# A change to a kernel

A Trainium2 kernel in raw Bass. Each change is traced through the code before it is run; then its result is given, and at the end why.

## The inputs

From the reference program:

~~~python
kernel_name = 'mk_flamingo_gated_d1_seqx_r8_348f5e'
~~~

The reference program's inputs, by name, type and shape:

~~~text
x: float32 [8, 128, 256]
ctx_2048: float32 [8, 128, 256]
g_xattn: float32 [1]
g_ffn: float32 [1]
L0_xattn_ssm_kernel: float32 [16, 256]
L0_xattn_D: float32 [16]
L0_ffn_router_w: float32 [256, 8]
L0_ffn_router_b: float32 [8]
L0_ffn_expert_w: float32 [8, 256, 256]
L0_ffn_expert_b: float32 [8, 256]
L0_ffn_out_w: float32 [256, 256]
L0_ffn_out_b: float32 [256]
~~~

## The kernel

This version passes the check below.

~~~python
from contextlib import ExitStack
import concourse.bass as bass
from concourse import mybir
F32 = mybir.dt.float32
F32R = mybir.dt.float32r
U32 = mybir.dt.uint32
ALU = mybir.AluOpType
ACT = mybir.ActivationFunctionType
P = 128
HD = 8
HB = HD // 2
EPS = 1e-5
RING = 4
SLOTS = 8
RAW = 4
LOADS = 4
SUMS = (17, 18, 19, 20)
ZTS = (26, 27, 28, 29)
WREL = (14, 17, 20, 23)
HALVED = (4, 5, 6, 7)
WARM_UP = (14, 0)
LATE_SUMS = (2, 4, 5, 7)
LATE_ZTS = (9, 10, 11, 12)
MIXED = (15, 17, 19, 21, 23, 26, 29)
TOEP = ((0, 2), (2, 2), (4, 4), (8, 4), (12, 4))
XSTD, X1STD = 15, 29
DVE_EVERY = 4
def flamingo_kernel(nc, x, ctx_in, g_xattn, g_ffn, ssm_kernel, ssm_d, router_w, router_b, expert_w, expert_b,
                    out_w, out_b, out):
    B, S, L = x.shape
    H = ssm_kernel.shape[0]
    E = expert_w.shape[0]
    C = L // P
    G = 2
    BG = B // G
    CB = C * BG
    NP = HD * HD - HB * HB
    NPU = HB * HD
    BL = B // LOADS
    EP = E // 2
    assert S == P and H * HD == P and L == C * P and C == 2 and E * 4 * L * 4 <= 16 * 2048
    with ExitStack() as stack:
        def sb(name, shape, dt=F32):
            return stack.enter_context(nc.sbuf_tensor(name, shape, dt))
        def sem(name):
            return stack.enter_context(nc.semaphore(name))
        x_t = sb("x_t", [P, B * L])
        ctx_t = sb("ctx_t", [P, B * L])
        q_t = sb("q_t", [P, B * L])
        ctxT_t = sb("ctxT_t", [P, G * CB * P])
        qT_t = sb("qT_t", [P, G * CB * P])
        kv_t = sb("kv_t", [P, SLOTS * CB * NP])
        toep_t = sb("toep_t", [P, H * L])
        zq_t = sb("zq_t", [P, G * CB * HD * P])
        w_hi_t = sb("w_hi_t", [P, C * E * L], F32R)
        w_lo_t = sb("w_lo_t", [P, C * E * L], F32R)
        zT_hi_t = sb("zT_hi_t", [P, B * C * P], F32R)
        zT_lo_t = sb("zT_lo_t", [P, B * C * P], F32R)
        wlast_t = sb("wlast_t", [P, E * L])
        mix_t = sb("mix_t", [P, BG * L])
        mixT_hi_t = sb("mixT_hi_t", [P, C * P], F32R)
        mixT_lo_t = sb("mixT_lo_t", [P, C * P], F32R)
        ow_hi_t = sb("ow_hi_t", [P, C * L], F32R)
        ow_lo_t = sb("ow_lo_t", [P, C * L], F32R)
        ow_t = sb("ow_t", [P, C * L])
        obias = sb("obias", [P, L])
        rw_t = sb("rw_t", [P, C * E])
        rwlast = sb("rwlast", [P, E])
        rw_hi = sb("rw_hi", [P, C * E], F32R)
        rw_lo = sb("rw_lo", [P, C * E], F32R)
        ident = sb("ident", [P, P])
        dcol = sb("dcol", [H, 1])
        gains = sb("gains", [P, 2])
        tgains = sb("tgains", [P, 2])
        halfg = sb("halfg", [P, 2])
        neghalf = sb("neghalf", [P, BG])
        stats = sb("stats", [P, B * 6])
        mv = sb("mv", [P, 2 * B * 2])
        vareps = sb("vareps", [P, 2 * B])
        rstd = sb("rstd", [P, 2 * B])
        qscale = sb("qscale", [P, B])
        lgT_sb = sb("lgT_sb", [E, BG * P])
        lg = sb("lg", [P, BG * E])
        top = sb("top", [P, BG * 8])
        topi = sb("topi", [P, BG * 8], U32)
        topf = sb("topf", [P, BG * 2])
        gap = sb("gap", [P, BG])
        tgap = sb("tgap", [P, BG])
        gate2 = sb("gate2", [P, 2 * BG])
        eids = sb("eids", [P, E])
        hit = sb("hit", [P, 2 * BG * E])
        gates_t = sb("gates_t", [P, B * E])
        scratch = nc.dram_tensor("kpad_dram", [H, L + P], F32, kind="Internal").ap()
        xv = x_t[:, :].rearrange("p (b l) -> p b l", b=B)
        cv = ctx_t[:, :].rearrange("p (b l) -> p b l", b=B)
        qv = q_t[:, :].rearrange("p (b l) -> p b l", b=B)
        ctxT = ctxT_t[:, :].rearrange("p (g c b n) -> p g c b n", g=G, c=C, b=BG)
        qT = qT_t[:, :].rearrange("p (g c b n) -> p g c b n", g=G, c=C, b=BG)
        ctxTm = ctxT_t[:, :].rearrange("p (g a n) -> p g a n", g=G, a=CB)
        qTm = qT_t[:, :].rearrange("p (g a n) -> p g a n", g=G, a=CB)
        kv = kv_t[:, :].rearrange("p (s a n) -> p s a n", s=SLOTS, a=CB)
        toep = toep_t[:, :].rearrange("p (h l) -> p h l", h=H)
        zq = zq_t[:, :].rearrange("p (g a i n) -> p g a i n", g=G, a=CB, i=HD)
        w_hi = w_hi_t[:, :].rearrange("p (c e n) -> p c e n", c=C, e=E)
        w_lo = w_lo_t[:, :].rearrange("p (c e n) -> p c e n", c=C, e=E)
        zT_hi = zT_hi_t[:, :].rearrange("p (b c n) -> p b c n", b=B, c=C)
        zT_lo = zT_lo_t[:, :].rearrange("p (b c n) -> p b c n", b=B, c=C)
        raw = ctx_t[:, :].rearrange("p (r c n) -> p r c n", r=RAW, c=C)
        wlast = wlast_t[:, :].rearrange("p (e n) -> p e n", e=E)
        mix = mix_t[:, :].rearrange("p (s n) -> p s n", s=BG)
        taps, kpad = mix_t[0:H, 0:L], mix_t[0:H, L:2 * L + P]
        mixT_hi = mixT_hi_t[:, :].rearrange("p (c n) -> p c n", c=C)
        mixT_lo = mixT_lo_t[:, :].rearrange("p (c n) -> p c n", c=C)
        ow_hi = ow_hi_t[:, :].rearrange("p (c n) -> p c n", c=C)
        ow_lo = ow_lo_t[:, :].rearrange("p (c n) -> p c n", c=C)
        rw = rw_t[:, :].rearrange("p (c n) -> p c n", c=C)
        lgv = lg[:, :].rearrange("p (b e) -> p b e", b=BG)
        topv = top[:, :].rearrange("p (b e) -> p b e", b=BG)
        topiv = topi[:, :].rearrange("p (b e) -> p b e", b=BG)
        topfv = topf[:, :].rearrange("p (b k) -> p b k", b=BG)
        hitv = hit[:, :].rearrange("p (k b e) -> p k b e", k=2, b=BG)
        gates = gates_t[:, :].rearrange("p (b e) -> p b e", b=B)
        mvv = mv[:, :].rearrange("p (b k) -> p b k", k=2)
        ring = [stack.enter_context(nc.psum_tensor(f"ring{i}", [P, 512], F32)) for i in range(RING)]
        red = [stack.enter_context(nc.psum_tensor(f"red{i}", [P, 512], F32)) for i in range(2)]
        zbank = stack.enter_context(nc.psum_tensor("zbank", [P, 512], F32))
        obank = stack.enter_context(nc.psum_tensor("obank", [P, 512], F32))
        zbanks = (zbank, red[1])
        s_kin, s_scr, s_gin, s_rin, s_ob = sem("s_kin"), sem("s_scr"), sem("s_gin"), sem("s_rin"), sem("s_ob")
        s_ctx = [sem(f"s_ctxin{i}") for i in range(LOADS)]
        s_x = [sem(f"s_xin{i}") for i in range(LOADS)]
        s_toep = [sem(f"s_toep{i}") for i in range(len(TOEP))]
        s_wlast, s_ow = sem("s_wlast"), sem("s_ow")
        s_raw = [sem(f"s_raw{i}") for i in range(E)]
        s_wb = [sem(f"s_wb{i}") for i in range(E)]
        s_rb, s_out = sem("s_rb"), sem("s_out")
        s_zero, s_ident, s_const, s_kv = sem("s_zero"), sem("s_ident"), sem("s_const"), sem("s_kv")
        s_kvd = sem("s_kvd")
        s_half_p = sem("s_half_p")
        s_rstd, s_wrel, s_rrel, s_one, s_xb = sem("s_rstd"), sem("s_wrel"), sem("s_rrel"), sem("s_one"), sem("s_xb")
        s_cT, s_qTp, s_conv, s_sum, s_zTp = sem("s_cT"), sem("s_qTp"), sem("s_conv"), sem("s_sum"), sem("s_zTp")
        s_lgT, s_lgp, s_exp, s_mixp, s_proj = sem("s_lgT"), sem("s_lgp"), sem("s_exp"), sem("s_mixp"), sem("s_proj")
        s_owhi = sem("s_owhi")
        s_tg, s_cTe, s_qTe, s_zhi, s_whi = sem("s_tg"), sem("s_cTe"), sem("s_qTe"), sem("s_zhi"), sem("s_whi")
        s_lgTe, s_lg, s_tgap, s_gelu, s_mixT = sem("s_lgTe"), sem("s_lg"), sem("s_tgap"), sem("s_gelu"), sem("s_mixT")
        s_kd, s_half, s_st, s_mv, s_ve, s_qs, s_q = (sem("s_kd"), sem("s_half"), sem("s_st"), sem("s_mv"),
                                                     sem("s_ve"), sem("s_qs"), sem("s_q"))
        s_zq, s_x1, s_z, s_zlo, s_wlo, s_rhl = (sem("s_zq"), sem("s_x1"), sem("s_z"), sem("s_zlo"), sem("s_wlo"),
                                                sem("s_rhl"))
        s_max, s_idx, s_gap, s_g, s_hit, s_gates = (sem("s_max"), sem("s_idx"), sem("s_gap"), sem("s_g"),
                                                    sem("s_hit"), sem("s_gates"))
        s_mix, s_y, s_mlo, s_owlo = sem("s_mix"), sem("s_y"), sem("s_mlo"), sem("s_owlo")
        block = stack.enter_context(nc.Block())
        BLOCKS = [(b, k) for k in range(EP) for b in range(BG)] + [(b, k) for b in range(BG, B) for k in range(EP)]
        def added(b, k):
            return 2 * BLOCKS.index((b, k)) + 2
        def rows(src, b0, n):
            return src[b0:b0 + n].rearrange("b s l -> s b l")
        def load(eng, dst, src, done, i):
            eng.dma_start(dst[:, BL * i:BL * (i + 1), :], rows(src, BL * i, BL)).then_inc(done[i], 16)
        def everywhere(src, offset, n):
            return bass.AP(src.tensor, offset, [[0, P], [1, n]])
        def backwards(tensor, width, offset):
            return bass.AP(tensor, offset + P - 1, [[width, P], [P, C], [-1, P]])
        def raw_weights(sp, e):
            if e >= RAW:
                sp.wait_ge(s_whi, e - RAW + 1)
                sp.wait_ge(s_wlo, e - RAW + 1)
            sp.dma_start(raw[:, e % RAW], expert_w[e].rearrange("(c p) n -> p c n", c=C)).then_inc(s_raw[e], 16)
        def raw_bias(sp, e):
            sp.wait_ge(s_raw[e], 16)
            sp.dma_start(raw[P - 1:P, e % RAW, 1, :], expert_b[e:e + 1, :]).then_inc(s_wb[e], 16)
        @block.sync
        def _(sp):
            sp.dma_start(taps[:, :], ssm_kernel).then_inc(s_kin, 16)
            sp.dma_start(dcol[:, :], ssm_d.rearrange("(h a) -> h a", a=1)).then_inc(s_kin, 16)
            sp.wait_ge(s_kd, 1)
            sp.wait_ge(s_const, 1)
            sp.dma_start(scratch, kpad[:, :]).then_inc(s_scr, 16)
            sp.wait_ge(s_scr, 16)
            for i, (h, n) in enumerate(TOEP):
                src = bass.AP(scratch.tensor, h * (P + L), [[1, P], [P + L, n], [1, L]])
                sp.dma_start(toep[:, h:h + n, :], src).then_inc(s_toep[i], 16)
            for i in range(2, LOADS):
                load(sp, xv, x, s_x, i)
            sp.dma_start(wlast, bass.AP(expert_w.tensor, (L - 1) * L, [[0, P], [L * L, E], [1, L]])).then_inc(s_wlast, 16)
            sp.dma_start(rw_t[:, :].rearrange("p (c n) -> p c n", c=C),
                         router_w.rearrange("(c p) n -> p c n", c=C)).then_inc(s_rin, 16)
            sp.dma_start(rwlast[:, :], everywhere(router_w, (L - 1) * E, E)).then_inc(s_rin, 16)
            sp.dma_start(obias[:, :], everywhere(out_b, 0, L)).then_inc(s_ob, 16)
            sp.dma_start(ow_t[:, :].rearrange("p (c n) -> p c n", c=C), out_w.rearrange("(c p) n -> p c n", c=C)).then_inc(s_ow, 16)
            sp.wait_ge(s_rin, 32)
            sp.dma_start(rw_t[P - 1:P, E:2 * E], router_b.rearrange("(a n) -> a n", a=1)).then_inc(s_rb, 16)
            sp.wait_ge(s_cT, B // BL)
            for e in range(RAW):
                raw_weights(sp, e)
            for e in range(RAW):
                raw_bias(sp, e)
            raw_weights(sp, RAW)
            for e in range(RAW + 1, E):
                raw_weights(sp, e)
                raw_bias(sp, e - 1)
            raw_bias(sp, E - 1)
            for b in range(B):
                sp.wait_ge(s_y, b + 1)
                sp.dma_start(out[b], xv[:, b, :]).then_inc(s_out, 16)
            sp.wait_ge(s_out, 16 * B)
        def by_vector(n):
            return n % DVE_EVERY == 0
        def products(eng, n, done):
            g, h = divmod(n, H)
            if n % H < DVE_EVERY:
                eng.wait_ge(s_cTe, (g + 1) * (BG // BL))
            if n >= SLOTS:
                eng.wait_ge(s_conv, n - SLOTS + 1)
            head = ctxTm[:, g, :, HD * h:HD * (h + 1)]
            lower = head[:, :, 0:HB]
            upper = head[:, :, HB:HD]
            dst = kv[:, n % SLOTS]
            eng.tensor_tensor(dst[:, :, 0:NPU].rearrange("p a (i j) -> p a i j", i=HB),
                               lower.unsqueeze(3).to_broadcast([P, CB, HB, HD]),
                               head.unsqueeze(2).to_broadcast([P, CB, HB, HD]), ALU.mult)
            eng.tensor_tensor(dst[:, :, NPU:NP].rearrange("p a (i j) -> p a i j", i=HB),
                               upper.unsqueeze(3).to_broadcast([P, CB, HB, HB]),
                               upper.unsqueeze(2).to_broadcast([P, CB, HB, HB]), ALU.mult).then_inc(done, 1)
        def halve_sum(eng, b, done):
            terms = zq[:, b // BG, :, :, :].rearrange("p (c b) i n -> p c b (i n)", c=C)[:, :, b % BG, :]
            eng.tensor_tensor(terms[:, :, 0:HB * P], terms[:, :, 0:HB * P], terms[:, :, HB * P:HD * P],
                              ALU.add).then_inc(done, 1)
        def inverse_std(pool, n):
            pool.wait_ge(s_ve, n + 1)
            pool.tensor_tensor(rstd[:, BG * n:BG * (n + 1)], vareps[:, BG * n:BG * (n + 1)], neghalf[:, :],
                               ALU.pow).then_inc(s_rstd, 1)
        def relative(eng, e, done):
            if e == 0:
                eng.wait_ge(s_wlast, 16)
            eng.wait_ge(s_wb[e], 16)
            r = e % RAW
            eng.tensor_tensor(raw[:, r, 0, :], raw[:, r, 0, :], wlast[:, e, :], ALU.subtract)
            eng.tensor_tensor(raw[0:P - 1, r, 1, :], raw[0:P - 1, r, 1, :], wlast[0:P - 1, e, :],
                              ALU.subtract).then_inc(done, 1)
        @block.gpsimd
        def _(pool):
            pool.memset(kpad[:, L:L + P], 0.0).then_inc(s_const, 1)
            pool.memset(ident[:, :], 0.0).then_inc(s_zero, 1)
            pool.wait_ge(s_zero, 1)
            pool.affine_select(out=ident[:, :], in_=ident[:, :], compare_op=ALU.not_equal, fill=1.0, base=0,
                               pattern=[[-1, P]], channel_multiplier=1).then_inc(s_ident, 1)
            pool.memset(neghalf[:, :], -0.5).then_inc(s_zero, 1)
            pool.iota(eids[:, :], pattern=[[1, E]], base=0, channel_multiplier=0,
                      allow_small_or_imprecise_dtypes=True).then_inc(s_const, 1)
            pool.wait_ge(s_zero, 2)
            for n in range(2 * H):
                if not by_vector(n):
                    products(pool, n, s_kv)
                if n == 1:
                    inverse_std(pool, 0)
                if n == XSTD:
                    inverse_std(pool, 1)
                if n == 13:
                    pool.wait_ge(s_rb, 16)
                    pool.tensor_tensor(rw[:, 0], rw[:, 0], rwlast[:, :], ALU.subtract)
                    pool.tensor_tensor(rw[0:P - 1, 1], rw[0:P - 1, 1], rwlast[0:P - 1, :],
                                       ALU.subtract).then_inc(s_rrel, 1)
                if n in WREL:
                    relative(pool, WREL.index(n), s_wrel)
                if n == ZTS[0] - 1:
                    pool.wait_ge(s_qTp, LOADS)
                    pool.memset(qv[:, :, L - 1:L], 1.0).then_inc(s_one, 1)
                if n == X1STD:
                    inverse_std(pool, 2)
            for e in range(len(WREL), E):
                relative(pool, e, s_wrel)
            pool.wait_ge(s_zq, 2 * H)
            for b in HALVED:
                halve_sum(pool, b, s_half_p)
            inverse_std(pool, 3)
            for b in range(B):
                if b == 0:
                    pool.wait_ge(s_half, 3)
                pool.wait_ge(s_z, b + 1)
                pool.tensor_tensor(xv[:, b, :], xv[:, b, :], obias[:, :], ALU.add).then_inc(s_xb, 1)
        @block.scalar
        def _(act):
            act.preload_act_table(ACT.Gelu_apprx_tanh)
            for i in range(2):
                load(act, cv, ctx_in, s_ctx, i)
            for i in range(2):
                load(act, xv, x, s_x, i)
            for i in range(2, LOADS):
                load(act, cv, ctx_in, s_ctx, i)
            act.dma_start(gains[:, 0:1], everywhere(g_xattn, 0, 1)).then_inc(s_gin, 16)
            act.dma_start(gains[:, 1:2], everywhere(g_ffn, 0, 1)).then_inc(s_gin, 16)
            def evacuate(dst, banks, ready, done, i):
                act.wait_ge(ready, i + 1)
                g, k = divmod(i, BG // BL)
                act.activation(dst[:, g, :, BL * k:BL * (k + 1), :].rearrange("p c b n -> p c (b n)"),
                               banks[i % 2][:, :].rearrange("p (c n) -> p c n", c=C), ACT.Copy).then_inc(done, 1)
            def split_weights(e):
                act.wait_ge(s_wrel, e + 1)
                act.activation(w_hi[:, :, e, :], raw[:, e % RAW], ACT.Copy).then_inc(s_whi, 1)
            def projection_high():
                act.wait_ge(s_ow, 16)
                act.activation(ow_hi_t[:, :], ow_t[:, :], ACT.Copy).then_inc(s_owhi, 1)
            def z_high(b):
                act.wait_ge(s_zTp, b + 1)
                act.activation(zT_hi[:, b].rearrange("p c n -> p (c n)"), zbanks[b % 2][:, 0:L], ACT.Copy).then_inc(s_zhi, 1)
            def route(g):
                act.wait_ge(s_lgT, g + 1)
                act.activation(lgT_sb[:, :], red[0][0:E, :], ACT.Copy).then_inc(s_lgTe, 1)
            def route_columns(g):
                act.wait_ge(s_lgp, g + 1)
                if g:
                    act.wait_ge(s_gates, g)
                act.activation(lg[:, :], red[1][:, 0:BG * E], ACT.Copy).then_inc(s_lg, 1)
            def route_gap(g):
                act.wait_ge(s_gap, g + 1)
                act.activation(tgap[:, :], gap[:, :], ACT.Tanh, scale=0.5).then_inc(s_tgap, 1)
            def activate(n):
                act.wait_ge(s_exp, n + 1)
                act.activation(ring[n % RING][:, :], ring[n % RING][:, :], ACT.Gelu_apprx_tanh).then_inc(s_gelu, 1)
            def mixed(b):
                act.wait_ge(s_mixp, b + 1)
                if b:
                    act.wait_ge(s_proj, b)
                act.activation(mixT_hi_t[:, :], obank[:, 0:C * P], ACT.Copy).then_inc(s_mixT, 1)
            for i in range(LOADS):
                evacuate(ctxT, red, s_cT, s_cTe, i)
            act.wait_ge(s_gin, 32)
            act.activation(tgains[:, :], gains[:, :], ACT.Tanh).then_inc(s_tg, 1)
            for i in range(2):
                evacuate(qT, (zbank, obank), s_qTp, s_qTe, i)
            for i in range(2, LOADS):
                evacuate(qT, (zbank, obank), s_qTp, s_qTe, i)
            for e in range(len(WREL)):
                split_weights(e)
            for b in range(BG):
                z_high(b)
            route(0)
            route_columns(0)
            route_gap(0)
            for j, (b, k) in enumerate(BLOCKS):
                activate(j)
                if len(WREL) + j < E:
                    split_weights(len(WREL) + j)
                if j == E - len(WREL):
                    projection_high()
                if j in LATE_ZTS:
                    z_high(BG + LATE_ZTS.index(j))
                if j == LATE_ZTS[-1] + 1:
                    route(1)
                if j == LATE_ZTS[-1] + 2:
                    route_columns(1)
                if j == LATE_ZTS[-1] + 3:
                    route_gap(1)
                if j in MIXED:
                    mixed(MIXED.index(j))
            mixed(B - 1)
        @block.tensor
        def _(pe):
            pe.wait_ge(s_ident, 1)
            def warm_up(n):
                for _ in range(n):
                    pe.transpose(ring[RING - 1][:, 0:P], ident[:, :], ident[:, :])
            def transposed(src, banks, produced, i):
                for c in range(C):
                    for b in range(BL):
                        last = pe.transpose(banks[i % 2][:, P * (BL * c + b):P * (BL * c + b + 1)],
                                            src[:, BL * i + b, P * c:P * (c + 1)], ident[:, :])
                last.then_inc(produced, 1)
            def context(i):
                pe.wait_ge(s_ctx[i], 16)
                if i >= 2:
                    pe.wait_ge(s_cTe, i - 1)
                transposed(cv, red, s_cT, i)
            def queries(i):
                pe.wait_ge(s_q, BL * (i + 1))
                if i >= 2:
                    pe.wait_ge(s_qTe, i - 1)
                transposed(qv, (zbank, obank), s_qTp, i)
            def ring_free(n):
                last = n - RING
                if last >= 2 * H:
                    pe.wait_ge(s_mix, 2 * (last - 2 * H + 1))
                elif last >= 0:
                    pe.wait_ge(s_zq, last + 1)
            def convolve(n):
                g, h = divmod(n, H)
                for i, (first, _) in enumerate(TOEP):
                    if n == first:
                        pe.wait_ge(s_toep[i], 16)
                if by_vector(n):
                    pe.wait_ge(s_kvd, n // DVE_EVERY + 1)
                else:
                    pe.wait_ge(s_kv, n - n // DVE_EVERY)
                ring_free(n)
                half = BG * NP
                y = ring[n % RING]
                src = kv[:, n % SLOTS].rearrange("p (c b) n -> p c (b n)", c=C)
                within, before = toep[:, h, P:2 * P], toep[:, h, 0:P]
                pe.matmul(y[:, 0:half], within, src[:, 0], start=True, stop=True)
                pe.matmul(y[:, half:2 * half], before, src[:, 0], start=True, stop=False)
                pe.matmul(y[:, half:2 * half], within, src[:, 1], start=False, stop=True).then_inc(s_conv, 1)
            def sum_channels(b):
                g = b // BG
                if b % BG == 0:
                    pe.wait_ge(s_zq, (g + 1) * H)
                if b >= 2:
                    pe.wait_ge(s_x1, b - 1)
                if b == BG:
                    pe.wait_ge(s_lgTe, 1)
                if b == BG + 1:
                    pe.wait_ge(s_lg, 1)
                n = HD
                if b in HALVED:
                    pe.wait_ge(s_half_p, HALVED.index(b) + 1)
                    n = HB
                for c in range(C):
                    for i in range(n):
                        last = pe.matmul(red[b % 2][:, P * c:P * (c + 1)], zq[:, g, BG * c + b % BG, i, :], ident[:, :],
                                         is_transpose=True, start=(i == 0), stop=(i == n - 1))
                last.then_inc(s_sum, 1)
            def z_transposed(b):
                pe.wait_ge(s_z, b + 1)
                if b >= 2:
                    pe.wait_ge(s_zlo, b - 1)
                for c in range(C):
                    last = pe.transpose(zbanks[b % 2][:, P * c:P * (c + 1)], qv[:, b, P * c:P * (c + 1)], ident[:, :])
                last.then_inc(s_zTp, 1)
            def route_logits(g):
                pe.wait_ge(s_rhl, 2)
                pe.wait_ge(s_zlo, BG * (g + 1))
                pe.wait_ge(s_x1, BG * (g + 1))
                own = slice(BG * g, BG * (g + 1))
                for c in range(C):
                    for n, (w, z) in enumerate(((rw_hi, zT_hi), (rw_hi, zT_lo), (rw_lo, zT_hi))):
                        last = pe.matmul(red[0][0:E, :], w[:, E * c:E * (c + 1)], z[:, own, c, :],
                                         start=(c == 0 and n == 0), stop=(c == C - 1 and n == 2))
                last.then_inc(s_lgT, 1)
            def route_rows(g):
                pe.wait_ge(s_lgTe, g + 1)
                for b in range(BG):
                    last = pe.transpose(red[1][:, E * b:E * (b + 1)], lgT_sb[:, P * b:P * (b + 1)], ident[0:E, 0:E])
                last.then_inc(s_lgp, 1)
            def experts(n, b, k):
                ring_free(2 * H + n)
                h = ring[n % RING]
                if b == 0:
                    pe.wait_ge(s_wlo, 2 * k + 2)
                for c in range(C):
                    hi, lo = zT_hi[:, b, c, :], zT_lo[:, b, c, :]
                    whi = w_hi[:, c, 2 * k:2 * k + 2, :].rearrange("p e n -> p (e n)")
                    wlo = w_lo[:, c, 2 * k:2 * k + 2, :].rearrange("p e n -> p (e n)")
                    pe.matmul(h[:, :], hi, whi, start=(c == 0), stop=False)
                    pe.matmul(h[:, :], hi, wlo, start=False, stop=False)
                    last = pe.matmul(h[:, :], lo, whi, start=False, stop=(c == C - 1))
                last.then_inc(s_exp, 1)
            def mix_transposed(b):
                pe.wait_ge(s_mix, added(b, EP - 1))
                if b:
                    pe.wait_ge(s_mlo, b)
                else:
                    pe.wait_ge(s_qTe, LOADS)
                for c in range(C):
                    last = pe.transpose(obank[:, P * c:P * (c + 1)], mix[:, b % BG, P * c:P * (c + 1)], ident[:, :])
                last.then_inc(s_mixp, 1)
            def project(b):
                if b == 0:
                    pe.wait_ge(s_owlo, 1)
                if b:
                    pe.wait_ge(s_y, b)
                pe.wait_ge(s_mlo, b + 1)
                for c in range(C):
                    pe.matmul(zbank[:, 0:L], mixT_hi[:, c, :], ow_hi[:, c, :], start=(c == 0), stop=False)
                    pe.matmul(zbank[:, 0:L], mixT_hi[:, c, :], ow_lo[:, c, :], start=False, stop=False)
                    last = pe.matmul(zbank[:, 0:L], mixT_lo[:, c, :], ow_hi[:, c, :], start=False, stop=(c == C - 1))
                last.then_inc(s_proj, 1)
            warm_up(WARM_UP[0])
            for i in range(LOADS):
                context(i)
            warm_up(WARM_UP[1])
            for n in range(2 * H):
                convolve(n)
                if n == 1:
                    queries(0)
                    queries(1)
                if n == 13:
                    queries(2)
                    queries(3)
                if n in SUMS:
                    sum_channels(SUMS.index(n))
                if n in ZTS:
                    z_transposed(ZTS.index(n))
                if n == ZTS[-1] + 1:
                    route_logits(0)
                if n == ZTS[-1] + 2:
                    route_rows(0)
            for j, (b, k) in enumerate(BLOCKS):
                experts(j, b, k)
                if j in LATE_SUMS:
                    sum_channels(BG + LATE_SUMS.index(j))
                if j in LATE_ZTS:
                    z_transposed(BG + LATE_ZTS.index(j))
                if j == LATE_ZTS[-1] + 1:
                    route_logits(1)
                if j == LATE_ZTS[-1] + 2:
                    route_rows(1)
                if j - 2 in MIXED:
                    project(MIXED.index(j - 2))
                if j in MIXED:
                    mix_transposed(MIXED.index(j))
            mix_transposed(B - 1)
            project(B - 1)
        @block.vector
        def _(dve):
            def statistics(b, n):
                dve.bn_stats(stats[:, 6 * b:6 * (b + 1)], xv[:, b, :]).then_inc(s_st, 1)
                dve.wait_ge(s_st, n + 1)
                dve.bn_aggr(mvv[:, n, :], stats[:, 6 * b:6 * (b + 1)]).then_inc(s_mv, 1)
            def add_eps(n):
                dve.wait_ge(s_mv, BG * (n + 1))
                dve.tensor_scalar(vareps[:, BG * n:BG * (n + 1)], mvv[:, BG * n:BG * (n + 1), 1], EPS, None,
                                  ALU.add).then_inc(s_ve, 1)
            def norm_x(g):
                for b in range(BG * g, BG * (g + 1)):
                    if b % BL == 0:
                        dve.wait_ge(s_x[b // BL], 16)
                    statistics(b, b)
                add_eps(g)
            def queries(g):
                own = slice(BG * g, BG * (g + 1))
                dve.wait_ge(s_rstd, g + 1)
                dve.wait_ge(s_tg, 1)
                dve.tensor_scalar(qscale[:, own], rstd[:, own], tgains[:, 0:1], None, ALU.mult).then_inc(s_qs, 1)
                dve.wait_ge(s_qs, g + 1)
                for b in range(BG * g, BG * (g + 1)):
                    dve.tensor_scalar(backwards(q_t, B * L, b * L), xv[:, b, :].rearrange("p (c n) -> p c n", c=C),
                                      mvv[:, b, 0:1], qscale[:, b:b + 1], ALU.subtract, ALU.mult).then_inc(s_q, 1)
            def query_products(n):
                g, h = divmod(n, H)
                if h == 0:
                    dve.wait_ge(s_qTe, (g + 1) * (BG // BL))
                dve.wait_ge(s_conv, n + 1)
                y = ring[n % RING][:, 0:CB * NP].rearrange("p (a n) -> p a n", a=CB)
                rows_lo = y[:, :, 0:NPU].rearrange("p a (i j) -> p a i j", i=HB)
                rows_hi = y[:, :, NPU:NP].rearrange("p a (i j) -> p a i j", i=HB)
                q = qTm[:, g, :, HD * h:HD * (h + 1)]
                dst = zq[:, g, :, :, HD * h:HD * (h + 1)]
                dve.tensor_tensor(dst[:, :, 0:HB, :], rows_lo, q[:, :, 0:HB].unsqueeze(3).to_broadcast([P, CB, HB, HD]),
                                  ALU.mult)
                q_hi = q[:, :, HB:HD].unsqueeze(3).to_broadcast([P, CB, HB, HB])
                dve.tensor_tensor(dst[:, :, HB:HD, HB:HD], rows_hi, q_hi, ALU.mult)
                dve.tensor_tensor(dst[:, :, HB:HD, 0:HB], rows_lo[:, :, :, HB:HD].rearrange("p a i j -> p a j i"), q_hi,
                                  ALU.mult).then_inc(s_zq, 1)
            def residual(b):
                dve.wait_ge(s_sum, b + 1)
                row = xv[:, b, :].rearrange("p (c n) -> p c n", c=C)
                dve.tensor_tensor(row, backwards(red[b % 2], 512, 0), row, ALU.add).then_inc(s_x1, 1)
                dve.wait_ge(s_x1, b + 1)
                statistics(b, B + b)
            def normalise(b):
                if b % BG == 0:
                    dve.wait_ge(s_rstd, 3 + b // BG)
                    dve.wait_ge(s_one, 1)
                dve.tensor_scalar(qv[:, b, 0:L - 1], xv[:, b, 0:L - 1], mvv[:, B + b, 0:1], rstd[:, B + b:B + b + 1],
                                  ALU.subtract, ALU.mult).then_inc(s_z, 1)
            def z_low(b):
                dve.wait_ge(s_zhi, b + 1)
                dve.tensor_tensor(zT_lo[:, b].rearrange("p c n -> p (c n)"), zbanks[b % 2][:, 0:L],
                                  zT_hi[:, b].rearrange("p c n -> p (c n)").bitcast(F32), ALU.subtract).then_inc(s_zlo, 1)
            def weights_low(e):
                dve.wait_ge(s_whi, e + 1)
                dve.tensor_tensor(w_lo[:, :, e, :], raw[:, e % RAW], w_hi[:, :, e, :].bitcast(F32),
                                  ALU.subtract).then_inc(s_wlo, 1)
            def projection_low():
                dve.wait_ge(s_owhi, 1)
                dve.tensor_tensor(ow_lo_t[:, :], ow_t[:, :], ow_hi_t[:, :].bitcast(F32), ALU.subtract).then_inc(s_owlo, 1)
            def mix_low(b):
                dve.wait_ge(s_mixT, b + 1)
                dve.tensor_tensor(mixT_lo_t[:, :], obank[:, 0:C * P], mixT_hi_t[:, :].bitcast(F32),
                                  ALU.subtract).then_inc(s_mlo, 1)
            def router_split():
                dve.wait_ge(s_rrel, 1)
                dve.tensor_copy(rw_hi[:, :], rw_t[:, :]).then_inc(s_rhl, 1)
                dve.wait_ge(s_rhl, 1)
                dve.tensor_tensor(rw_lo[:, :], rw_t[:, :], rw_hi[:, :].bitcast(F32), ALU.subtract).then_inc(s_rhl, 1)
            def choose(g):
                dve.wait_ge(s_lg, g + 1)
                for b in range(BG):
                    dve.max(topv[:, b, :], lgv[:, b, :]).then_inc(s_max, 1)
                dve.wait_ge(s_max, BG * (g + 1))
                if g:
                    dve.wait_ge(s_tgap, g)
                dve.tensor_tensor(gap[:, :], topv[:, :, 0], topv[:, :, 1], ALU.subtract).then_inc(s_gap, 1)
                for b in range(BG):
                    last = dve.max_index(topiv[:, b, :], topv[:, b, :], lgv[:, b, :])
                last.then_inc(s_idx, 1)
                dve.wait_ge(s_idx, 2 * g + 1)
                dve.tensor_copy(topfv, topiv[:, :, 0:2]).then_inc(s_idx, 1)
            def weigh(g):
                dve.wait_ge(s_tgap, g + 1)
                dve.wait_ge(s_half, 2)
                dve.tensor_scalar(gate2[:, 0:BG], tgap[:, :], halfg[:, 0:1], halfg[:, 0:1], ALU.mult, ALU.add).then_inc(s_g, 1)
                dve.tensor_scalar(gate2[:, BG:2 * BG], tgap[:, :], halfg[:, 1:2], halfg[:, 0:1], ALU.mult,
                                  ALU.add).then_inc(s_g, 1)
                dve.wait_ge(s_idx, 2 * g + 2)
                for k in range(2):
                    dve.tensor_tensor(hitv[:, k], eids[:, :].unsqueeze(1).to_broadcast([P, BG, E]),
                                      topfv[:, :, k:k + 1].to_broadcast([P, BG, E]), ALU.is_equal).then_inc(s_hit, 1)
                dve.wait_ge(s_g, 2 * g + 2)
                dve.wait_ge(s_hit, 4 * g + 2)
                for k in range(2):
                    dve.tensor_tensor(hitv[:, k], hitv[:, k],
                                      gate2[:, BG * k:BG * (k + 1)].unsqueeze(2).to_broadcast([P, BG, E]),
                                      ALU.mult).then_inc(s_hit, 1)
                dve.wait_ge(s_hit, 4 * g + 4)
                dve.tensor_tensor(gates[:, BG * g:BG * (g + 1), :], hitv[:, 0], hitv[:, 1], ALU.add).then_inc(s_gates, 1)
            def accumulate(n, b, k):
                dve.wait_ge(s_gelu, n + 1)
                if k == 0 and b % BG == 0:
                    dve.wait_ge(s_gates, b // BG + 1)
                if k == 0 and b >= BG:
                    dve.wait_ge(s_mixp, b - BG + 1)
                acc = mix[:, b % BG, :]
                for e in range(2):
                    gate = gates[:, b, 2 * k + e:2 * k + e + 1]
                    if k == 0 and e == 0:
                        dve.tensor_scalar(acc, ring[n % RING][:, 0:L], gate, None, ALU.mult).then_inc(s_mix, 1)
                    else:
                        dve.wait_ge(s_mix, 2 * n + 1 if e else added(b, k - 1))
                        dve.scalar_tensor_tensor(out=acc, in0=ring[n % RING][:, L * e:L * (e + 1)], scalar=gate, in1=acc, op0=ALU.mult,
                                                 op1=ALU.add).then_inc(s_mix, 1)
            def finish(b):
                dve.wait_ge(s_proj, b + 1)
                dve.wait_ge(s_xb, b + 1)
                dve.tensor_tensor(xv[:, b, :], zbank[:, 0:L], xv[:, b, :], ALU.add).then_inc(s_y, 1)
            dve.wait_ge(s_kin, 32)
            dve.tensor_copy(kpad[:, 0:L - 1], bass.AP(mix_t, L - 1, [[BG * L, H], [-1, L - 1]]))
            dve.tensor_tensor(kpad[:, L - 1:L], taps[:, 0:1], dcol[:, :], ALU.add).then_inc(s_kd, 1)
            norm_x(0)
            products(dve, 0, s_kvd)
            queries(0)
            for n in range(2 * H):
                if n % DVE_EVERY == 1 and n + 3 < 2 * H:
                    products(dve, n + 3, s_kvd)
                query_products(n)
                if n == 5:
                    norm_x(1)
                if n == 10:
                    queries(1)
                if n == 14:
                    router_split()
                    dve.tensor_scalar(halfg[:, 0:1], tgains[:, 1:2], 0.5, None, ALU.mult).then_inc(s_half, 1)
                    dve.tensor_scalar(halfg[:, 1:2], tgains[:, 1:2], -0.5, None, ALU.mult).then_inc(s_half, 1)
                    dve.wait_ge(s_ob, 16)
                    dve.tensor_scalar(obias[:, :], obias[:, :], tgains[:, 1:2], None, ALU.mult).then_inc(s_half, 1)
                if n - 1 in SUMS:
                    residual(SUMS.index(n - 1))
                if n - 1 == SUMS[-1]:
                    add_eps(2)
                if n - 2 in WREL:
                    weights_low(WREL.index(n - 2))
                if n == ZTS[0] - 1:
                    for b in range(BG):
                        normalise(b)
                if n in ZTS:
                    z_low(ZTS.index(n))
            choose(0)
            weigh(0)
            for j, (b, k) in enumerate(BLOCKS):
                accumulate(j, b, k)
                if j in LATE_SUMS:
                    residual(BG + LATE_SUMS.index(j))
                if j == LATE_SUMS[-1]:
                    add_eps(3)
                if j % 2 == 0 and len(WREL) + j // 2 < E:
                    weights_low(len(WREL) + j // 2)
                if j == LATE_ZTS[0] - 1:
                    for s in range(BG, B):
                        normalise(s)
                if j in LATE_ZTS:
                    z_low(BG + LATE_ZTS.index(j))
                if j == LATE_ZTS[-1] + 2:
                    choose(1)
                if j == LATE_ZTS[-1] + 3:
                    weigh(1)
                if j == LATE_SUMS[-1] + 1:
                    projection_low()
                if j - 2 in MIXED:
                    finish(MIXED.index(j - 2))
                if j in MIXED:
                    mix_low(MIXED.index(j))
            mix_low(B - 1)
            finish(B - 1)
_INS = ["x", "ctx_2048", "g_xattn", "g_ffn", "L0_xattn_ssm_kernel", "L0_xattn_D", "L0_ffn_router_w", "L0_ffn_router_b",
        "L0_ffn_expert_w", "L0_ffn_expert_b", "L0_ffn_out_w", "L0_ffn_out_b"]
def kernel(**inputs):
    import numpy as _np
    import concourse.bacc as _bacc
    from concourse import mybir as _mybir
    from concourse.bass_utils import run_bass_kernel_spmd as _run
    nc = _bacc.Bacc("TRN2", target_bir_lowering=False, num_devices=1)
    arrays, args = {}, []
    for name in _INS:
        a = _np.ascontiguousarray(inputs[name])
        arrays[f"in_{name}"] = a
        args.append(nc.dram_tensor(f"in_{name}", a.shape, _mybir.dt.from_np(a.dtype), kind="ExternalInput").ap())
    shape = inputs["x"].shape
    args.append(nc.dram_tensor("out_0", shape, _mybir.dt.float32, kind="ExternalOutput").ap())
    flamingo_kernel(nc, *args)
    r = _run(nc, [arrays], core_ids=[0])
    return r.results[0]["out_0"]
~~~

## The check

Each version is built for the chip and then run in the instruction-level simulator with its race detector on. The run must end, and the outputs must be finite and agree with the reference within bounds. A version can fail by a data race, a semaphore race, a deadlock, NaN or inf, wrong values, a read of memory that it has not written, or a refusal by the build. The simulator fills memory that was never written with NaN and refuses most reads of bytes that still belong to an earlier tile. The race detector takes semaphore waits and drains, with what follows from them, as order. Queue order serves between TensorE's matmuls and transposes, except in the row-tile case below; on another engine it does not order a compute instruction's write after an earlier compute instruction's read, whatever the distance. It also counts as data races, when nothing orders them, two engines on one PSUM bank and 32-partition quadrant, reads included; two matmuls from different row tiles of one tiling mode into one bank and quadrant; and two Pool instructions in which different Q7 cores both read or both write the same 16 partitions, the cores being counted from each operand's start partition. A wait on an engine's compute instruction covers its earlier compute instructions. Most reads of SBUF or PSUM bytes last written under another tensor's name are refused, padding included.

## Change 1, to the kernel above

~~~diff
--- before.py
+++ after.py
@@ -15,8 +15,8 @@
 RAW = 4
 LOADS = 4
 SUMS = (17, 18, 19, 20)
-ZTS = (26, 27, 28, 29)
-WREL = (14, 17, 20, 23)
+ZTS = (28, 29, 30, 31)
+WREL = (18, 21, 24, 27)
 HALVED = (4, 5, 6, 7)
 WARM_UP = (14, 0)
 LATE_SUMS = (2, 4, 5, 7)
@@ -24,7 +24,7 @@
 MIXED = (15, 17, 19, 21, 23, 26, 29)
 TOEP = ((0, 2), (2, 2), (4, 4), (8, 4), (12, 4))
 XSTD, X1STD = 15, 29
-DVE_EVERY = 4
+BY_VECTOR = (0, 4, 8, 12)
 def flamingo_kernel(nc, x, ctx_in, g_xattn, g_ffn, ssm_kernel, ssm_d, router_w, router_b, expert_w, expert_b,
                     out_w, out_b, out):
     B, S, L = x.shape
@@ -78,6 +78,7 @@
         mv = sb("mv", [P, 2 * B * 2])
         vareps = sb("vareps", [P, 2 * B])
         rstd = sb("rstd", [P, 2 * B])
+        shift = sb("shift", [P, 2 * B])
         qscale = sb("qscale", [P, B])
         lgT_sb = sb("lgT_sb", [E, BG * P])
         lg = sb("lg", [P, BG * E])
@@ -140,7 +141,7 @@
         s_rstd, s_wrel, s_rrel, s_one, s_xb = sem("s_rstd"), sem("s_wrel"), sem("s_rrel"), sem("s_one"), sem("s_xb")
         s_cT, s_qTp, s_conv, s_sum, s_zTp = sem("s_cT"), sem("s_qTp"), sem("s_conv"), sem("s_sum"), sem("s_zTp")
         s_lgT, s_lgp, s_exp, s_mixp, s_proj = sem("s_lgT"), sem("s_lgp"), sem("s_exp"), sem("s_mixp"), sem("s_proj")
-        s_owhi = sem("s_owhi")
+        s_owhi, s_shift = sem("s_owhi"), sem("s_shift")
         s_tg, s_cTe, s_qTe, s_zhi, s_whi = sem("s_tg"), sem("s_cTe"), sem("s_qTe"), sem("s_zhi"), sem("s_whi")
         s_lgTe, s_lg, s_tgap, s_gelu, s_mixT = sem("s_lgTe"), sem("s_lg"), sem("s_tgap"), sem("s_gelu"), sem("s_mixT")
         s_kd, s_half, s_st, s_mv, s_ve, s_qs, s_q = (sem("s_kd"), sem("s_half"), sem("s_st"), sem("s_mv"),
@@ -177,6 +178,8 @@
             sp.wait_ge(s_kd, 1)
             sp.wait_ge(s_const, 1)
             sp.dma_start(scratch, kpad[:, :]).then_inc(s_scr, 16)
+            for i in range(2, LOADS):
+                load(sp, cv, ctx_in, s_ctx, i)
             sp.wait_ge(s_scr, 16)
             for i, (h, n) in enumerate(TOEP):
                 src = bass.AP(scratch.tensor, h * (P + L), [[1, P], [P + L, n], [1, L]])
@@ -206,10 +209,10 @@
                 sp.dma_start(out[b], xv[:, b, :]).then_inc(s_out, 16)
             sp.wait_ge(s_out, 16 * B)
         def by_vector(n):
-            return n % DVE_EVERY == 0
+            return n in BY_VECTOR
         def products(eng, n, done):
             g, h = divmod(n, H)
-            if n % H < DVE_EVERY:
+            if n % H < 2:
                 eng.wait_ge(s_cTe, (g + 1) * (BG // BL))
             if n >= SLOTS:
                 eng.wait_ge(s_conv, n - SLOTS + 1)
@@ -231,16 +234,20 @@
             pool.wait_ge(s_ve, n + 1)
             pool.tensor_tensor(rstd[:, BG * n:BG * (n + 1)], vareps[:, BG * n:BG * (n + 1)], neghalf[:, :],
                                ALU.pow).then_inc(s_rstd, 1)
-        def relative(eng, e, done):
-            if e == 0:
-                eng.wait_ge(s_wlast, 16)
-            eng.wait_ge(s_wb[e], 16)
-            r = e % RAW
-            eng.tensor_tensor(raw[:, r, 0, :], raw[:, r, 0, :], wlast[:, e, :], ALU.subtract)
-            eng.tensor_tensor(raw[0:P - 1, r, 1, :], raw[0:P - 1, r, 1, :], wlast[0:P - 1, e, :],
-                              ALU.subtract).then_inc(done, 1)
         @block.gpsimd
         def _(pool):
+            def relative(e):
+                if e == 0:
+                    pool.wait_ge(s_wlast, 16)
+                pool.wait_ge(s_wb[e], 16)
+                r = e % RAW
+                pool.tensor_tensor(raw[:, r, 0, :], raw[:, r, 0, :], wlast[:, e, :], ALU.subtract)
+                pool.tensor_tensor(raw[0:P - 1, r, 1, :], raw[0:P - 1, r, 1, :], wlast[0:P - 1, e, :],
+                                   ALU.subtract).then_inc(s_wrel, 1)
+            def weights_low(e):
+                pool.wait_ge(s_whi, e + 1)
+                pool.tensor_tensor(w_lo[:, :, e, :], raw[:, e % RAW], w_hi[:, :, e, :].bitcast(F32),
+                                   ALU.subtract).then_inc(s_wlo, 1)
             pool.memset(kpad[:, L:L + P], 0.0).then_inc(s_const, 1)
             pool.memset(ident[:, :], 0.0).then_inc(s_zero, 1)
             pool.wait_ge(s_zero, 1)
@@ -263,14 +270,18 @@
                     pool.tensor_tensor(rw[0:P - 1, 1], rw[0:P - 1, 1], rwlast[0:P - 1, :],
                                        ALU.subtract).then_inc(s_rrel, 1)
                 if n in WREL:
-                    relative(pool, WREL.index(n), s_wrel)
+                    relative(WREL.index(n))
+                if n - 2 in WREL:
+                    weights_low(WREL.index(n - 2))
                 if n == ZTS[0] - 1:
                     pool.wait_ge(s_qTp, LOADS)
                     pool.memset(qv[:, :, L - 1:L], 1.0).then_inc(s_one, 1)
                 if n == X1STD:
                     inverse_std(pool, 2)
             for e in range(len(WREL), E):
-                relative(pool, e, s_wrel)
+                relative(e)
+            for e in range(len(WREL), E):
+                weights_low(e)
             pool.wait_ge(s_zq, 2 * H)
             for b in HALVED:
                 halve_sum(pool, b, s_half_p)
@@ -287,8 +298,6 @@
                 load(act, cv, ctx_in, s_ctx, i)
             for i in range(2):
                 load(act, xv, x, s_x, i)
-            for i in range(2, LOADS):
-                load(act, cv, ctx_in, s_ctx, i)
             act.dma_start(gains[:, 0:1], everywhere(g_xattn, 0, 1)).then_inc(s_gin, 16)
             act.dma_start(gains[:, 1:2], everywhere(g_ffn, 0, 1)).then_inc(s_gin, 16)
             def evacuate(dst, banks, ready, done, i):
@@ -302,6 +311,12 @@
             def projection_high():
                 act.wait_ge(s_ow, 16)
                 act.activation(ow_hi_t[:, :], ow_t[:, :], ACT.Copy).then_inc(s_owhi, 1)
+            def normalise(b):
+                if b % BG == 0:
+                    act.wait_ge(s_shift, 1 + b // BG)
+                    act.wait_ge(s_one, 1)
+                act.activation(qv[:, b, 0:L - 1], xv[:, b, 0:L - 1], ACT.Identity, scale=rstd[:, B + b:B + b + 1],
+                               bias=shift[:, B + b:B + b + 1]).then_inc(s_z, 1)
             def z_high(b):
                 act.wait_ge(s_zTp, b + 1)
                 act.activation(zT_hi[:, b].rearrange("p c n -> p (c n)"), zbanks[b % 2][:, 0:L], ACT.Copy).then_inc(s_zhi, 1)
@@ -334,17 +349,26 @@
                 evacuate(qT, (zbank, obank), s_qTp, s_qTe, i)
             for e in range(len(WREL)):
                 split_weights(e)
+            normalise(0)
+            normalise(1)
             for b in range(BG):
                 z_high(b)
-            route(0)
-            route_columns(0)
-            route_gap(0)
+                if b + 2 < BG:
+                    normalise(b + 2)
             for j, (b, k) in enumerate(BLOCKS):
                 activate(j)
                 if len(WREL) + j < E:
                     split_weights(len(WREL) + j)
+                if j == 0:
+                    route(0)
+                if j == 1:
+                    route_columns(0)
+                    route_gap(0)
                 if j == E - len(WREL):
                     projection_high()
+                if j == LATE_ZTS[0] - 1:
+                    for s in range(BG, B):
+                        normalise(s)
                 if j in LATE_ZTS:
                     z_high(BG + LATE_ZTS.index(j))
                 if j == LATE_ZTS[-1] + 1:
@@ -390,9 +414,9 @@
                     if n == first:
                         pe.wait_ge(s_toep[i], 16)
                 if by_vector(n):
-                    pe.wait_ge(s_kvd, n // DVE_EVERY + 1)
+                    pe.wait_ge(s_kvd, BY_VECTOR.index(n) + 1)
                 else:
-                    pe.wait_ge(s_kv, n - n // DVE_EVERY)
+                    pe.wait_ge(s_kv, n + 1 - sum(by_vector(m) for m in range(n)))
                 ring_free(n)
                 half = BG * NP
                 y = ring[n % RING]
@@ -491,16 +515,16 @@
                     sum_channels(SUMS.index(n))
                 if n in ZTS:
                     z_transposed(ZTS.index(n))
-                if n == ZTS[-1] + 1:
-                    route_logits(0)
-                if n == ZTS[-1] + 2:
-                    route_rows(0)
             for j, (b, k) in enumerate(BLOCKS):
                 experts(j, b, k)
                 if j in LATE_SUMS:
                     sum_channels(BG + LATE_SUMS.index(j))
                 if j in LATE_ZTS:
                     z_transposed(BG + LATE_ZTS.index(j))
+                if j == 0:
+                    route_logits(0)
+                if j == 1:
+                    route_rows(0)
                 if j == LATE_ZTS[-1] + 1:
                     route_logits(1)
                 if j == LATE_ZTS[-1] + 2:
@@ -558,20 +582,15 @@
                 dve.tensor_tensor(row, backwards(red[b % 2], 512, 0), row, ALU.add).then_inc(s_x1, 1)
                 dve.wait_ge(s_x1, b + 1)
                 statistics(b, B + b)
-            def normalise(b):
-                if b % BG == 0:
-                    dve.wait_ge(s_rstd, 3 + b // BG)
-                    dve.wait_ge(s_one, 1)
-                dve.tensor_scalar(qv[:, b, 0:L - 1], xv[:, b, 0:L - 1], mvv[:, B + b, 0:1], rstd[:, B + b:B + b + 1],
-                                  ALU.subtract, ALU.mult).then_inc(s_z, 1)
+            def offsets(n):
+                own = slice(BG * n, BG * (n + 1))
+                dve.wait_ge(s_rstd, n + 1)
+                dve.scalar_tensor_tensor(out=shift[:, own], in0=mvv[:, own, 0], scalar=-1.0, in1=rstd[:, own],
+                                         op0=ALU.mult, op1=ALU.mult).then_inc(s_shift, 1)
             def z_low(b):
                 dve.wait_ge(s_zhi, b + 1)
                 dve.tensor_tensor(zT_lo[:, b].rearrange("p c n -> p (c n)"), zbanks[b % 2][:, 0:L],
                                   zT_hi[:, b].rearrange("p c n -> p (c n)").bitcast(F32), ALU.subtract).then_inc(s_zlo, 1)
-            def weights_low(e):
-                dve.wait_ge(s_whi, e + 1)
-                dve.tensor_tensor(w_lo[:, :, e, :], raw[:, e % RAW], w_hi[:, :, e, :].bitcast(F32),
-                                  ALU.subtract).then_inc(s_wlo, 1)
             def projection_low():
                 dve.wait_ge(s_owhi, 1)
                 dve.tensor_tensor(ow_lo_t[:, :], ow_t[:, :], ow_hi_t[:, :].bitcast(F32), ALU.subtract).then_inc(s_owlo, 1)
@@ -641,7 +660,7 @@
             products(dve, 0, s_kvd)
             queries(0)
             for n in range(2 * H):
-                if n % DVE_EVERY == 1 and n + 3 < 2 * H:
+                if by_vector(n + 3):
                     products(dve, n + 3, s_kvd)
                 query_products(n)
                 if n == 5:
@@ -658,11 +677,8 @@
                     residual(SUMS.index(n - 1))
                 if n - 1 == SUMS[-1]:
                     add_eps(2)
-                if n - 2 in WREL:
-                    weights_low(WREL.index(n - 2))
                 if n == ZTS[0] - 1:
-                    for b in range(BG):
-                        normalise(b)
+                    offsets(2)
                 if n in ZTS:
                     z_low(ZTS.index(n))
             choose(0)
@@ -673,11 +689,8 @@
                     residual(BG + LATE_SUMS.index(j))
                 if j == LATE_SUMS[-1]:
                     add_eps(3)
-                if j % 2 == 0 and len(WREL) + j // 2 < E:
-                    weights_low(len(WREL) + j // 2)
                 if j == LATE_ZTS[0] - 1:
-                    for s in range(BG, B):
-                        normalise(s)
+                    offsets(3)
                 if j in LATE_ZTS:
                     z_low(BG + LATE_ZTS.index(j))
                 if j == LATE_ZTS[-1] + 2:
~~~

### Trace

1. The diff, hunk by hunk.
 - `ZTS` becomes 28..31, `WREL` becomes 18, 21, 24, 27, and `BY_VECTOR = (0, 4, 8, 12)` replaces `DVE_EVERY`.
 - New SBUF tensor `shift` [P, 2B] and semaphore `s_shift`.
 - The `cv` loads 2 and 3 move from the ScalarE queue to `sp`, after the `scratch` store.
 - `by_vector`, the `s_cTe` guard in `products` (`n % H < 2`), and the `s_kv`/`s_kvd` thresholds in `convolve` change.
 - `relative` and `weights_low` both run on Pool. In the loop, `weights_low` runs at `n - 2 in WREL`. After it, all remaining `relative` calls run, then all remaining `weights_low` calls, then `halve_sum`.
 - `normalise` moves to ScalarE as Identity with scale `rstd` and bias `shift`. VectorE computes `shift` in `offsets`.
 - `route(0)`, `route_columns(0)`, `route_gap(0)`, `route_logits(0)` and `route_rows(0)` move into block steps j=0 and j=1.
 - VectorE loses `weights_low` and `normalise`.

2. Sizes. `L == C * P` and `C == 2` give L=256, and the assertion `E * 4 * L * 4 <= 16 * 2048` gives E≤8. `HALVED` ends at 7, so B=8, BG=4, BL=2. H=16, so 2H=32. `MIXED` reaches 29, so BLOCKS must have more than 29 entries. BLOCKS holds B*EP=8*EP entries, so EP=4 and E=8. BLOCKS begins (0,0), (1,0), (2,0), (3,0), (0,1).

3. Do the `products` counts still match? Vector items are 0, 4, 8, 12. Item 0 is issued before the loop, and 4, 8, 12 at n=1, 5, 9 through `by_vector(n + 3)`. `BY_VECTOR.index(n) + 1` gives 1..4. For Pool items, n=1 waits for 2-1=1, n=13 for 14-4=10, and n=31 for 32-4=28. Each equals the Pool items issued so far, so the counts agree.

4. Is the narrower `s_cTe` guard enough? In group 0, VectorE waits at n=0 and Pool at n=1. In group 1 every item is on Pool, and n=16 waits for 4. Slot 0, written by VectorE for n=8, is rewritten by Pool at n=16 after `s_conv` ≥ 9. Convolution 8 itself waited for `s_kvd` ≥ 3, so both the earlier write and the read are ordered.

5. Does moving the `cv` loads open a race with `raw`, which shares `ctx_t`? `context(i)` waits for `s_ctx[i]`, and `sp.wait_ge(s_cT, B // BL)` waits for 4 before the first `raw` load. Those bytes are ordered.

6. New operand `shift`. `offsets(2)` runs on VectorE at n=27, waits for `s_rstd` ≥ 3, and writes columns 8..11. `rstd` comes from Pool at n=29, after `s_ve` ≥ 3, itself incremented after `s_mv` ≥ 12 at n=21. Pool reaches n=29 with `s_conv` ≥ 22, already available while VectorE stands at n=27. ScalarE waits for `s_shift` ≥ 1 and `s_one` ≥ 1, and the latter follows `s_qTp` ≥ 4, so `qv` has been read. A per-partition scale and bias are legal, since the Trainium skill (ScalarE: Activation LUTs) allows `[128,1]` pointer operands for both.

7. First four weight sets. Pool does `relative(0)` at 18, and ScalarE `split_weights(0)` waits for `s_wrel` ≥ 1. Pool `weights_low(0)` at 20 waits for `s_whi` ≥ 1. Before its splits ScalarE needs `s_qTp` up to 4, produced at convolution 13. The last, `weights_low(3)`, falls at n=29 and needs `s_whi` ≥ 4, which follows the `relative(3)` of n=27. All four complete. `s_wlo` reaches 4, so the `sp` loads of `raw` for e=4..7, waiting for 1..4, are released.

8. Group 0 tail. `z_transposed(0..3)` follow convolutions 28..31. `z_high` on ScalarE is interleaved with `normalise(2)` and `normalise(3)`. `z_low` increments let `z_transposed(2)` and `(3)` pass. TensorE then runs `experts(0)` with `s_wlo` ≥ 2, already 4. `route_logits(0)` has `s_zlo` ≥ 4 and `s_x1` ≥ 4, which frees `red[0]`. ScalarE at j=0 does `activate(0)`, `split_weights(4)`, `route(0)`. TensorE j=1 does `experts(1)` and `route_rows(0)` with `s_lgTe` ≥ 1. These complete.

9. Pool tail. After n=31 it issues `relative(4..7)`, which need `s_wb[4..7]` only and complete, giving `s_wrel`=8. Next comes `weights_low(4)` to `weights_low(7)`, waiting for `s_whi` ≥ 5, 6, 7, 8. Only then follow `pool.wait_ge(s_zq, 2 * H)` and `halve_sum(pool, 4, s_half_p)`. Question: who supplies `s_whi`=8, and does that supplier depend on `s_half_p`?

10. ScalarE in the block loop runs `activate(j)`, then `split_weights(len(WREL) + j)`. So j=0 gives `s_whi`=5, j=1 gives 6, j=2 gives 7, and j=3 gives 8. The last stands behind `activate(3)`, whose line is `act.wait_ge(s_exp, n + 1)`, that is `s_exp` ≥ 4.

11. TensorE. `s_exp` becomes 4 only after `experts(3, ...)`. Its stream at j=2 is `experts(2, ...)`, then `if j in LATE_SUMS: sum_channels(BG + 0)`. 2 is in `LATE_SUMS`, so `sum_channels(4)` runs. 4 is in `HALVED`, so it executes `pe.wait_ge(s_half_p, 1)`. `s_exp` stands at 3, and `experts(3)` is behind this wait in the same stream.

12. Closing the circle. `s_half_p` ≥ 1 needs Pool past `weights_low(7)`, which needs `s_whi` ≥ 8. That needs ScalarE past `activate(3)`, which needs `s_exp` ≥ 4, which needs TensorE past its `s_half_p` wait. Could another instruction increment one of these? `s_half_p` is incremented only in Pool's `halve_sum`, `s_whi` only in `split_weights`, and `s_exp` only in `experts`. The circle has no exit. It was absent before the diff because `weights_low(4..7)` sat on VectorE.

13. Remaining places. `offsets(3)` and the late `normalise` at j=8 lie beyond the stop and are not reached. `w_lo` on Pool has all operands in SBUF starting at partition 0, so no PSUM access arises. Each core works on its own partitions. The new `s_shift` has one incrementing engine.

14. Weighing. The riskiest new accesses before the stop, `shift` and kv slot 0, are ordered by `s_shift` and `s_conv`. The circle of steps 9 to 12 depends on fixed thresholds and program order, so it is met on every schedule, with TensorE at j=2, ScalarE at j=3 and Pool at `weights_low(7)`. The forecast is a deadlock.

Verdict before the run: it deadlocks (chance of passing: 3 in 100).

### Result

The version deadlocked.

~~~text
DeadlockException: Deadlock detected!
simulate(): machine quiescent with 52 timeline(s) still parked — deadlock:
  core 0 I-108: parked on SemWait { wait: SyncWait { sync_type: semaphore, id: 191, ant_name: Some("s_y"), wait_mode: sem_ge_imm, wait_value: Some(1), wait_reg: None }, receive_overhead_ns: 0 }
  core 0 I-1457: parked on SemWait { wait: SyncWait { sync_type: semaphore, id: 152, ant_name: Some("s_sum"), wait_mode: sem_ge_imm, wait_value: Some(5), wait_reg: None }, receive_overhead_ns: 7 }
  core 0 I-267: parked on SemWait { wait: SyncWait { sync_type: semaphore, id: 165, ant_name: Some("s_whi"), wait_mode: sem_ge_imm, wait_value: Some(8), wait_reg: None }, receive_overhead_ns: 35 }
[cut]
~~~

## Trying a fix

Steps 9 to 12 found this fault. I-267 at `s_whi` ≥ 8 is Pool's `weights_low(7)`; I-1457 at `s_sum` ≥ 5 is VectorE's `residual(4)`, and I-108 at `s_y` ≥ 1 the output loop. The rest is cut. The halving has to precede the late `weights_low` calls.

~~~diff
--- before.py
+++ after.py
@@ -281,9 +281,9 @@
             for e in range(len(WREL), E):
                 relative(e)
-            for e in range(len(WREL), E):
-                weights_low(e)
             pool.wait_ge(s_zq, 2 * H)
             for b in HALVED:
                 halve_sum(pool, b, s_half_p)
+            for e in range(len(WREL), E):
+                weights_low(e)
             inverse_std(pool, 3)
             for b in range(B):
~~~

`halve_sum` now needs only `s_zq` ≥ 32, which VectorE reaches without any late weight set. TensorE passes j=2, `s_exp` reaches 4, and ScalarE supplies `s_whi` = 8. `experts` at j=8 and j=12 need `s_wlo` of 6 and 8, supplied by then. `inverse_std(pool, 3)` still precedes `offsets(3)`. No count or allocation changes. The main risk is an unseen race in the late `normalise` path, which appears ordered by `s_shift` and `s_one`. Chance of passing: 88 in 100.

The patched version passed the check.

The run confirms that no deadlock is left and that no new race appeared, in the simulator and not on a chip. The patch cures the fault: the halvings no longer stand behind a late `weights_low` call. `s_zq` ≥ 32 is not all that they need, as said before the run: they still stand behind `relative(4)` to `relative(7)`, which wait for `s_wb[4]` to `s_wb[7]`, and the `raw` loads behind those need `s_whi` and `s_wlo` only up to 4. Nor did the halvings have to precede all the late `weights_low` calls. Halving between `weights_low(6)` and `weights_low(7)` would also serve, since the seventh split needs only `s_exp` ≥ 3; it is enough that `weights_low(7)` follows the first halving.

## Why change 1 failed

The deciding rule comes from the code: each engine takes its stream in order, and a cycle of waits whose increments each lie behind another of those waits cannot be left. Before the change, the late `weights_low` calls ran on VectorE, so the halvings stood behind none of the splits of sets 4 to 7. A chip would hang too: the Trainium skill (Debugging Trainium Hangs) names unsatisfiable semaphore waits as a cause.

The trace in hindsight. The forecast of the trace was right, and steps 9 to 12 decided it. The wait for the eighth split shows that seven had been counted, so ScalarE had passed j=1 with the group 0 routing, and the tail in step 8 completed as traced. Step 13's late `offsets(3)` and `normalise` at j=8 were not reached there; the patched version runs them and passes. No second fault showed behind the first.

To carry over. When work moves onto an engine ahead of a step that another engine waits for, follow each increment that the moved waits need back through its producer's stream and the waits ahead of it there, over as many engines as it takes, and check that none of those waits needs that step.
